# PSUM bank assignment for the four paired products of the composed linear layers, in a hand-synchronised four-layer kernel

A Trainium2 kernel in raw Bass, reviewed for correctness before it was run.

## The reference

~~~python
import numpy as np
import jax
import jax.numpy as jnp
def _softmax(x, axis=-1):
    return jax.nn.softmax(x, axis=axis)
def _gelu(x):
    return jax.nn.gelu(x, approximate=True)
def _silu(x):
    return jax.nn.silu(x)
def _sigmoid(x):
    return jax.nn.sigmoid(x)
def _layernorm(x, axis=-1, eps=1e-05):
    m = jnp.mean(x, axis=axis, keepdims=True)
    v = jnp.var(x, axis=axis, keepdims=True)
    return (x - m) / jnp.sqrt(v + eps)
def _scatter_add(tgt, idx, src, axis=0):
    return tgt.at[idx].add(src)
def _segment_sum(src, seg, n):
    return jax.ops.segment_sum(src, seg, n)
kernel_name = 'mk_cond_resid_d4_seqx_r8_8c8696'
def setup_inputs(seed: int=0):
    np.random.seed(seed)
    _w = jnp.asarray
    def _rec_inputs():
        import jax
        import jax.numpy as jnp
        _rk = jax.random.key(seed)
        x = 7.22e-05 + 1 * jax.random.normal(jax.random.fold_in(_rk, 1), (8, 256, 128), jnp.float32)
        _lenS = 256 - jax.random.randint(jax.random.fold_in(_rk, 7), (8,), 0, max(1, 256 // 4) + 1, jnp.int32)
        _lenS2 = 256 - jax.random.randint(jax.random.fold_in(_rk, 8), (8,), 0, max(1, 256 // 4) + 1, jnp.int32)
        cond_8 = jax.random.uniform(jax.random.fold_in(_rk, 11), (8, 8), jnp.float32, 0.0, 0.999837)
        return (x, cond_8)
    x, cond_8 = _rec_inputs()
    def _L0_cond_setup():
        import jax, jax.numpy as jnp
        import numpy as np
        key = jax.random.key(seed)
        k1, k2, k3, k4, k5 = jax.random.split(key, 5)
        B, N, T, O, G = (32, 32, 128, 128, 8)
        x = jax.random.normal(k1, (B, N, T), dtype=jnp.float32)
        y = jax.random.uniform(k2, (B, G), dtype=jnp.float32)
        weight = jax.random.normal(k3, (G, O, T), dtype=jnp.float32) * (1.0 / np.sqrt(T))
        mask = jax.random.uniform(k4, (O, T), dtype=jnp.float32)
        bias = jax.random.normal(k5, (O,), dtype=jnp.float32)
        return {'x': x, 'y': y, 'weight': weight, 'mask': mask, 'bias': bias}
    _L0_cond_all = _L0_cond_setup()
    _L0_cond_in = {k: v for k, v in _L0_cond_all.items() if k in ('weight', 'mask', 'bias')}
    del _L0_cond_all
    def _L1_cond_setup():
        import jax, jax.numpy as jnp
        import numpy as np
        R = 16
        ALPHA = 32.0
        SCALING = ALPHA / R
        key = jax.random.key(seed)
        ks = jax.random.split(key, 6)
        B, T, C, O, E = (16, 1500, 128, 128, 8)
        x = jax.random.normal(ks[0], (B, T, C), dtype=jnp.float32)
        w = jax.random.uniform(ks[1], (B, E), dtype=jnp.float32)
        W_base = jax.random.normal(ks[2], (O, C), dtype=jnp.float32) * 0.02
        b_base = jax.random.normal(ks[3], (O,), dtype=jnp.float32) * 0.02
        As = jax.random.normal(ks[4], (E, R, C), dtype=jnp.float32) * 0.02
        Bs = jax.random.normal(ks[5], (E, O, R), dtype=jnp.float32) * 0.02
        return {'x': x, 'w': w, 'W_base': W_base, 'b_base': b_base, 'As': As, 'Bs': Bs}
    _L1_cond_all = _L1_cond_setup()
    _L1_cond_in = {k: v for k, v in _L1_cond_all.items() if k in ('W_base', 'b_base', 'As', 'Bs')}
    del _L1_cond_all
    def _L2_cond_setup():
        import jax, jax.numpy as jnp
        import numpy as np
        TOP_K = 2
        NUM_MOE_LAYERS = 12
        def _gemma_mlp(x, gate_w, up_w, down_w):
            g = jnp.einsum('bsh,hi->bsi', x, gate_w)
            u = jnp.einsum('bsh,hi->bsi', x, up_w)
            return jnp.einsum('bsi,ih->bsh', jax.nn.gelu(g, approximate=True) * u, down_w)
        key = jax.random.key(seed)
        ks = jax.random.split(key, 8)
        B, S, H, I, E = (32, 32, 128, 512, 8)
        std = 0.02
        return {'x': jax.random.normal(ks[0], (B, S, H), jnp.float32), 'router_logits': jax.random.normal(ks[1], (B, E), jnp.float32), 'skill_gate': jax.random.normal(ks[2], (E, H, I), jnp.float32) * std, 'skill_up': jax.random.normal(ks[3], (E, H, I), jnp.float32) * std, 'skill_down': jax.random.normal(ks[4], (E, I, H), jnp.float32) * std, 'shared_gate': jax.random.normal(ks[5], (H, I), jnp.float32) * std, 'shared_up': jax.random.normal(ks[6], (H, I), jnp.float32) * std, 'shared_down': jax.random.normal(ks[7], (I, H), jnp.float32) * std}
    _L2_cond_all = _L2_cond_setup()
    _L2_cond_in = {k: v for k, v in _L2_cond_all.items() if k in ('skill_gate', 'skill_up', 'skill_down', 'shared_gate', 'shared_up', 'shared_down')}
    del _L2_cond_all
    def _L3_cond_setup():
        import jax, jax.numpy as jnp
        import numpy as np
        B, S, D = (16, 256, 128)
        E, H = (8, 256)
        key = jax.random.key(seed)
        ks = jax.random.split(key, 8)
        scale = 0.02
        x = jax.random.normal(ks[0], (B, S, D), dtype=jnp.float32)
        opcode_onehot = jax.random.uniform(ks[1], (B, E), dtype=jnp.float32)
        W_up = jax.random.normal(ks[2], (E, H, D), dtype=jnp.float32) * scale
        b_up = jnp.zeros((E, H), dtype=jnp.float32)
        W_gate = jax.random.normal(ks[3], (E, H, D), dtype=jnp.float32) * scale
        b_gate = jnp.zeros((E, H), dtype=jnp.float32)
        W_down = jax.random.normal(ks[4], (E, D, H), dtype=jnp.float32) * scale
        b_down = jnp.zeros((E, D), dtype=jnp.float32)
        return {'x': x, 'opcode_onehot': opcode_onehot, 'W_up': W_up, 'b_up': b_up, 'W_gate': W_gate, 'b_gate': b_gate, 'W_down': W_down, 'b_down': b_down}
    _L3_cond_all = _L3_cond_setup()
    _L3_cond_in = {k: v for k, v in _L3_cond_all.items() if k in ('W_up', 'b_up', 'W_gate', 'b_gate', 'W_down', 'b_down')}
    del _L3_cond_all
    return {'x': x, 'cond_8': cond_8, 'L0_cond_weight': _L0_cond_in['weight'], 'L0_cond_mask': _L0_cond_in['mask'], 'L0_cond_bias': _L0_cond_in['bias'], 'L1_cond_W_base': _L1_cond_in['W_base'], 'L1_cond_b_base': _L1_cond_in['b_base'], 'L1_cond_As': _L1_cond_in['As'], 'L1_cond_Bs': _L1_cond_in['Bs'], 'L2_cond_skill_gate': _L2_cond_in['skill_gate'], 'L2_cond_skill_up': _L2_cond_in['skill_up'], 'L2_cond_skill_down': _L2_cond_in['skill_down'], 'L2_cond_shared_gate': _L2_cond_in['shared_gate'], 'L2_cond_shared_up': _L2_cond_in['shared_up'], 'L2_cond_shared_down': _L2_cond_in['shared_down'], 'L3_cond_W_up': _L3_cond_in['W_up'], 'L3_cond_b_up': _L3_cond_in['b_up'], 'L3_cond_W_gate': _L3_cond_in['W_gate'], 'L3_cond_b_gate': _L3_cond_in['b_gate'], 'L3_cond_W_down': _L3_cond_in['W_down'], 'L3_cond_b_down': _L3_cond_in['b_down']}
def reference(x, cond_8, L0_cond_weight, L0_cond_mask, L0_cond_bias, L1_cond_W_base, L1_cond_b_base, L1_cond_As, L1_cond_Bs, L2_cond_skill_gate, L2_cond_skill_up, L2_cond_skill_down, L2_cond_shared_gate, L2_cond_shared_up, L2_cond_shared_down, L3_cond_W_up, L3_cond_b_up, L3_cond_W_gate, L3_cond_b_gate, L3_cond_W_down, L3_cond_b_down):
    import jax
    import jax.numpy as jnp
    def _L0_cond_ref(x, y, weight, mask, bias):
        import jax, jax.numpy as jnp
        import numpy as np
        masked_w = weight * mask[None, :, :]
        w_bot = jnp.einsum('bg,got->bot', y, masked_w)
        return jnp.einsum('bnt,bot->bno', x, w_bot) + bias
    def _L1_cond_ref(x, w, W_base, b_base, As, Bs):
        import jax, jax.numpy as jnp
        import numpy as np
        R = 16
        ALPHA = 32.0
        SCALING = ALPHA / R
        out = jnp.einsum('btc,oc->bto', x, W_base) + b_base
        h = jnp.einsum('btc,erc->bter', x, As)
        lora = jnp.einsum('bter,eor,be->bto', h, Bs, w)
        return out + lora * SCALING
    def _L2_cond_ref(x, router_logits, skill_gate, skill_up, skill_down, shared_gate, shared_up, shared_down):
        import jax, jax.numpy as jnp
        import numpy as np
        TOP_K = 2
        NUM_MOE_LAYERS = 12
        def _gemma_mlp(x, gate_w, up_w, down_w):
            g = jnp.einsum('bsh,hi->bsi', x, gate_w)
            u = jnp.einsum('bsh,hi->bsi', x, up_w)
            return jnp.einsum('bsi,ih->bsh', jax.nn.gelu(g, approximate=True) * u, down_w)
        B = x.shape[0]
        E = skill_gate.shape[0]
        rw = jax.nn.softmax(router_logits.astype(jnp.float32), axis=-1)
        w, sel = jax.lax.top_k(rw, TOP_K)
        w = w / w.sum(axis=-1, keepdims=True)
        w = w.astype(x.dtype)
        scale = 1.0 / NUM_MOE_LAYERS
        w = scale * w + (1.0 - scale) * jax.lax.stop_gradient(w)
        dense_w = jnp.zeros((B, E), x.dtype).at[jnp.arange(B)[:, None], sel].add(w)
        def step(acc, params):
            g, u, d, we = params
            return (acc + we[:, None, None] * _gemma_mlp(x, g, u, d), None)
        out, _ = jax.lax.scan(step, jnp.zeros_like(x), (skill_gate, skill_up, skill_down, dense_w.T))
        out = out + _gemma_mlp(x, shared_gate, shared_up, shared_down)
        return out
    def _L3_cond_ref(x, opcode_onehot, W_up, b_up, W_gate, b_gate, W_down, b_down):
        import jax, jax.numpy as jnp
        import numpy as np
        B, S, D = (16, 256, 128)
        E, H = (8, 256)
        expert = jnp.argmax(opcode_onehot, axis=-1)
        wu, bu = (W_up[expert], b_up[expert])
        wg, bg = (W_gate[expert], b_gate[expert])
        wd, bd = (W_down[expert], b_down[expert])
        up = jnp.einsum('bsd,bhd->bsh', x, wu) + bu[:, None, :]
        gate = jnp.einsum('bsd,bhd->bsh', x, wg) + bg[:, None, :]
        hidden = jax.nn.silu(up) * gate
        out = jnp.einsum('bsh,bdh->bsd', hidden, wd) + bd[:, None, :]
        return out
    x = x + _L0_cond_ref(x, cond_8, L0_cond_weight, L0_cond_mask, L0_cond_bias)
    x = x + _L1_cond_ref(x, cond_8, L1_cond_W_base, L1_cond_b_base, L1_cond_As, L1_cond_Bs)
    x = x + _L2_cond_ref(x, cond_8, L2_cond_skill_gate, L2_cond_skill_up, L2_cond_skill_down, L2_cond_shared_gate, L2_cond_shared_up, L2_cond_shared_down)
    x = x + _L3_cond_ref(x, cond_8, L3_cond_W_up, L3_cond_b_up, L3_cond_W_gate, L3_cond_b_gate, L3_cond_W_down, L3_cond_b_down)
    return x
_drawn_inputs = setup_inputs
def setup_inputs(seed=0):
    import zlib
    import numpy as np
    out = dict(_drawn_inputs(seed))
    spreads = {'L3_cond_b_up': (0.0, 0.8), 'L3_cond_b_gate': (0.0, 0.8), 'L3_cond_b_down': (0.0, 0.322)}
    factors = {'L1_cond_b_base': 4.871,
     'L2_cond_skill_gate': 3.502,
     'L2_cond_skill_up': 3.439,
     'L2_cond_skill_down': 3.378,
     'L3_cond_W_up': 3.686,
     'L3_cond_W_gate': 3.691,
     'L3_cond_W_down': 3.583,
     'L2_cond_shared_gate': 2.737,
     'L2_cond_shared_down': 2.678}
    for name, (base, spread) in spreads.items():
        noise = np.random.default_rng([zlib.crc32(name.encode()), seed]).standard_normal(out[name].shape)
        drawn = base * np.exp(spread * noise) if base else spread * noise
        out[name] = jnp.asarray(drawn.astype(out[name].dtype))
    for name, factor in factors.items():
        out[name] = (out[name] * factor).astype(out[name].dtype)
    return out
~~~

## The kernel before

This version failed with a data race:

~~~text
PsumBankConflict: PSUM bank conflict (core 0): DVE READ(up0) and the earlier PE WRITE(up0) both use PSUM bank 2, partitions 0-31, and nothing orders them: the earlier instruction is PE instruction #22 and engine DVE is only synchronized with PE instructions through #20. Two engines may not access one 2048-byte PSUM bank within the same 32-partition quadrant at the same time, reads included and whether or not their bytes overlap (here partitions 0-127 on PE and 0-127 on DVE): the bank is one single-ported RAM per partition and the hardware does not arbitrate. On trn2 the NEFF runs to completion and NRT reports TRAINIUM_NC_ERROR_TYPE_PSUM_COLLISION (NRT_EXEC_COMPLETED_WITH_ERR, code 1004), a colliding read can return corrupted data and a colliding Activation or DVE write is mostly dropped; measured for every pairing of a PE write, an Activation read or write and a DVE read or write in one block, clean across quadrants and across banks. Order the two with a semaphore wait, or put them on different banks. (neuron-cc's scheduler fences such pairs, in a pass concourse does not run; Tile serializes the accesses to each PSUM bank.)
Prior Instruction I-115 :  PE Matmult out=[dt.float32@up0_set+384:[[512, 128], [1, 128]]] in=[dt.float32@r1_b_set+384:[[1024, 128], [1, 128]], dt.float32@w0_b_set+384:[[1024, 128], [1, 128]]] start_tensor_calc=True stop_tensor_calc=True tile_size=(128, 128) tile_position=(0, 0)  update:S[m_sum]++1
[cut]
~~~

~~~python
from contextlib import ExitStack
import numpy as np
import concourse.bass as bass
from concourse import mybir
F32 = mybir.dt.float32
F32R = mybir.dt.float32r
I32 = mybir.dt.int32
ALU = mybir.AluOpType
ACT = mybir.ActivationFunctionType
AX_X = mybir.AxisListType.X
P = 128
B, S, D = 8, 256, 128
E = 8
RANK = 16
LORA_SCALE = 32.0 / RANK
I_MOE = 512
H_L3 = 256
TOKENS = B * S
PAIR = 2 * S
PAIRS = B // 2
SLAB = 3 * 256
SLAB_GU = 512
HALVES = I_MOE // 256
SLABS_EXPERTS = E * HALVES
SLABS_L3 = E
SHARED_AT = (SLABS_EXPERTS + SLABS_L3) * SLAB
SLABS = SLABS_EXPERTS + SLABS_L3 + HALVES
MOE_LAYER_SCALE = 1.0 / 12
TBLK = D // RANK
UNITS_SHARED = PAIRS * 4
UNITS_ROUTED = B * 4
PREPS = UNITS_ROUTED + B
R0 = UNITS_SHARED
T0 = UNITS_SHARED + UNITS_ROUTED
W_SLOTS = 4
DMA = 16
C_BLOCK = 0
C_DELTA = C_BLOCK + E
C_RANK = C_DELTA + RANK
C_IDENT = C_RANK + E
C_COLS = C_IDENT + P
def build(nc, xT, cond, consts, w_l0, lin, vecs, slabs, outT):
    with ExitStack() as ctx:
        def sb(name, shape, dt=F32):
            return ctx.enter_context(nc.sbuf_tensor(name, shape, dt))
        def bank(name):
            return ctx.enter_context(nc.psum_tensor(name, [P, 512], F32))
        def sem(name):
            return ctx.enter_context(nc.semaphore(name))
        w_all = sb("w_all", [P, SLABS * SLAB])
        x_in = sb("x_in", [P, TOKENS])
        cond_sb = sb("cond_sb", [P, B, E])
        const_sb = sb("const_sb", [P, C_COLS])
        w_l0_sb = sb("w_l0_sb", [P, TBLK, P])
        lin_sb = sb("lin_sb", [P, 4, P])
        vec_sb = sb("vec_sb", [P, 2 + 5 * E])
        block_of = const_sb[:, C_BLOCK:C_BLOCK + E]
        delta = const_sb[:, C_DELTA:C_DELTA + RANK]
        rank_e = const_sb[:, C_RANK:C_RANK + E]
        ident = const_sb[:, C_IDENT:C_IDENT + P]
        mask, lora_a, lora_bT, w_baseT = (lin_sb[:, k, :] for k in range(4))
        bias_l0, bias_l1 = vec_sb[:, 0:1], vec_sb[:, 1:2]
        bias_l3 = vec_sb[:, 2:].rearrange("p (k e) -> p k e", e=E)
        cond_blk = sb("cond_blk", [P, B, E])
        cond_row = sb("cond_row", [P, B])
        y_diag = sb("y_diag", [P, B, RANK])
        lora_bw = sb("lora_bw", [P, B, P])
        base_i = sb("base_i", [P, P])
        w0_b = sb("w0_b", [P, B, P])
        r1_b = sb("r1_b", [P, B, P])
        m_b = sb("m_b", [P, B, P])
        c_b = sb("c_b", [P, B])
        x_res = sb("x_res", [P, TOKENS])
        x_hi = sb("x_hi", [P, TOKENS], F32R)
        x_lo = sb("x_lo", [P, TOKENS], F32R)
        top1 = sb("top1", [P, B])
        shifted = sb("shifted", [P, B, E])
        expd = sb("expd", [P, B, E])
        exp_sum = sb("exp_sum", [P, B])
        probs = sb("probs", [P, B, E])
        hit = sb("hit", [P, 2, B, E])
        key = sb("key", [P, B, E])
        first = sb("first", [P, 2, B])
        one_hot = sb("one_hot", [P, 2, B, E])
        rest = sb("rest", [P, B, E])
        top2 = sb("top2", [P, B])
        picked = sb("picked", [P, 2, B, E])
        w_pick = sb("w_pick", [P, 2, B])
        w_sum = sb("w_sum", [P, B])
        w_norm = sb("w_norm", [P, 2, B])
        w_part = sb("w_part", [P, 2, B])
        w_route = sb("w_route", [P, 2 * B])
        slab_at = sb("slab_at", [1, PREPS], I32)
        bias_prod = sb("bias_prod", [P, 5, B, E])
        bias_b = sb("bias_b", [P, 5, B])
        sh_hi = sb("sh_hi", [P, HALVES * SLAB], F32R)
        sh_lo = sb("sh_lo", [P, HALVES * SLAB], F32R)
        w_hi = sb("w_hi", [P, W_SLOTS, SLAB], F32R)
        w_lo = sb("w_lo", [P, W_SLOTS, SLAB], F32R)
        h_act = sb("h_act", [P, 2, 512])
        h_full = sb("h_full", [P, 2, 512])
        h_hi = sb("h_hi", [P, 2, 512], F32R)
        h_lo = sb("h_lo", [P, 2, 512], F32R)
        gate_ps = [bank("gate0"), bank("gate1")]
        up_ps = [bank("up0"), bank("up1")]
        acc_ps = [bank("acc0"), bank("acc1")]
        spare = [bank("spare0"), bank("spare1")]
        d_small, d_lin, d_w_l0, d_x, d_shared, d_experts, d_l3 = (
            sem(n) for n in ("d_small", "d_lin", "d_w_l0", "d_x", "d_shared", "d_experts", "d_l3"))
        d_out = sem("d_out")
        dve_step = sem("dve_step")
        y_ready, bw_ready = sem("y_ready"), sem("bw_ready")
        w0_sum, lora_sum = sem("w0_sum"), sem("lora_sum")
        w0_ready, r1_ready = sem("w0_ready"), sem("r1_ready")
        m_sum, m_ready = sem("m_sum"), sem("m_ready")
        c_sum, c_ready = sem("c_sum"), sem("c_ready")
        x2_sum, x2_ready, x2_hi, x2_lo = sem("x2_sum"), sem("x2_ready"), sem("x2_hi"), sem("x2_lo")
        shift_ready, exp_ready, table_ready = sem("shift_ready"), sem("exp_ready"), sem("table_ready")
        sh_hi_ready, sh_lo_ready = sem("sh_hi_ready"), sem("sh_lo_ready")
        gate_ready, up_ready = sem("gate_ready"), sem("up_ready")
        act_done, prod_done = sem("act_done"), sem("prod_done")
        h_hi_done, h_lo_done = sem("h_hi_done"), sem("h_lo_done")
        down_done, acc_read = sem("down_done"), sem("acc_read")
        gu_hi_done, gu_lo_done = sem("gu_hi_done"), sem("gu_lo_done")
        wd_hi_done, wd_lo_done = sem("wd_hi_done"), sem("wd_lo_done")
        x3_hi, x3_lo = sem("x3_hi"), sem("x3_lo")
        block = ctx.enter_context(nc.Block())
        def rows(ap, b):
            return ap.unsqueeze(1).to_broadcast([P, b, ap.shape[-1]])
        @block.sync
        def _(sp):
            sp.dma_start(cond_sb[:, :, :], cond.unsqueeze(0).to_broadcast([P, B, E])).then_inc(d_small, DMA)
            sp.dma_start(lin_sb[:, :, :], lin).then_inc(d_lin, DMA)
            sp.dma_start(w_l0_sb[:, :, :], w_l0).then_inc(d_w_l0, DMA)
            sp.dma_start(x_in[:, :], xT).then_inc(d_x, DMA)
            sp.dma_start(w_all[:, SHARED_AT:], slabs[:, SHARED_AT:]).then_inc(d_shared, DMA)
            for e in range(E):
                at = slice(e * HALVES * SLAB, (e + 1) * HALVES * SLAB)
                sp.dma_start(w_all[:, at], slabs[:, at]).then_inc(d_experts, DMA)
            for e in range(0, E, 2):
                at = slice((SLABS_EXPERTS + e) * SLAB, (SLABS_EXPERTS + e + 2) * SLAB)
                sp.dma_start(w_all[:, at], slabs[:, at]).then_inc(d_l3, DMA)
            for b in range(B):
                sp.wait_ge(acc_read, PAIRS + B + b + 1)
                sp.dma_start(outT[:, b * S:(b + 1) * S], x_in[:, b * S:(b + 1) * S]).then_inc(d_out, DMA)
            sp.wait_ge(d_out, B * DMA)
        @block.tensor
        def _(pe):
            def mm(out, lhsT, rhs, start, stop):
                return nc.tensor.matmul(out, lhsT, rhs, start=start, stop=stop)
            def split_product(out, a_hi, a_lo, b_hi, b_lo, start=True, stop=True):
                mm(out, a_hi, b_hi, start, False)
                mm(out, a_lo, b_hi, False, False)
                return mm(out, a_hi, b_lo, False, stop)
            pe.wait_ge(y_ready, 1)
            pe.wait_ge(d_w_l0, DMA)
            for k in range(TBLK):
                at = (k % 4) * P
                last = mm(spare[k // 4][:, at:at + P], w_l0_sb[:, k, :],
                          y_diag[:].rearrange("p b t -> p (b t)"), True, True)
                if k % 4 == 3:
                    last.then_inc(w0_sum, 1)
            for k in range(2):
                pe.wait_ge(bw_ready, k + 1)
                mm(gate_ps[k][:], lora_a, lora_bw[:, 4 * k:4 * k + 4, :].rearrange("p b o -> p (b o)"),
                   True, True).then_inc(lora_sum, 1)
            pe.wait_ge(r1_ready, 2)
            for b in range(B):
                last = mm(acc_ps[1][:, b:b + 1], r1_b[:, b, :], bias_l0, True, True)
            last.then_inc(c_sum, 1)
            pe.wait_ge(w0_ready, 2)
            for b in range(B):
                at = (b % 4) * P
                last = mm(up_ps[b // 4][:, at:at + P], w0_b[:, b, :], r1_b[:, b, :], True, True)
                if b % 2 == 1:
                    last.then_inc(m_sum, 1)
            pe.wait_ge(d_x, DMA)
            def x2(p):
                pe.wait_ge(m_ready, p + 1)
                if p >= 2:
                    pe.wait_ge(x2_ready, p - 1)
                for k in range(2):
                    b = 2 * p + k
                    last = mm(spare[p % 2][:, k * S:(k + 1) * S], m_b[:, b, :],
                              x_in[:, b * S:(b + 1) * S], True, True)
                last.then_inc(x2_sum, 1)
            def banks_free(u, first_use):
                if not first_use:
                    pe.wait_ge(act_done, u - 1)
                    pe.wait_ge(prod_done, u - 1)
            def shared_up(p, c, first_use=False):
                u = 4 * p + c
                banks_free(u, first_use)
                at = (c // 2) * SLAB + (c % 2) * P
                tok = bass.ds(p * PAIR, PAIR)
                for out, off, done in ((gate_ps[c % 2], 0, gate_ready), (up_ps[c % 2], 256, up_ready)):
                    w = slice(at + off, at + off + P)
                    split_product(out[:], sh_hi[:, w], sh_lo[:, w], x_hi[:, tok], x_lo[:, tok]).then_inc(done, 1)
            def hidden_split(u):
                pe.wait_ge(h_hi_done, u + 1)
                pe.wait_ge(h_lo_done, u + 1)
            def shared_down(p, c, first_use=False):
                u = 4 * p + c
                hidden_split(u)
                if c == 0 and not first_use:
                    pe.wait_ge(acc_read, p)
                at = (c // 2) * SLAB + SLAB_GU + (c % 2) * P
                w = slice(at, at + P)
                split_product(acc_ps[0][:], sh_hi[:, w], sh_lo[:, w], h_hi[:, c % 2, :], h_lo[:, c % 2, :],
                              c == 0, c == 3).then_inc(down_done, 1)
            def slab_up(u, q, slot, b):
                banks_free(u, False)
                pe.wait_ge(gu_hi_done, q + 1)
                pe.wait_ge(gu_lo_done, q + 1)
                tok = bass.ds(b * S, S)
                for out, off, done in ((gate_ps[slot % 2], 0, gate_ready), (up_ps[slot % 2], 256, up_ready)):
                    for c in range(2):
                        w = slice(off + c * P, off + (c + 1) * P)
                        last = split_product(out[:, c * S:(c + 1) * S], w_hi[:, slot, w], w_lo[:, slot, w],
                                             x_hi[:, tok], x_lo[:, tok])
                    last.then_inc(done, 1)
            def slab_down(u, q, slot, acc, start, stop):
                hidden_split(u)
                pe.wait_ge(wd_hi_done, q + 1)
                pe.wait_ge(wd_lo_done, q + 1)
                for c in range(2):
                    w = slice(SLAB_GU + c * P, SLAB_GU + (c + 1) * P)
                    h = slice(c * S, (c + 1) * S)
                    last = split_product(acc[:, 0:S], w_hi[:, slot, w], w_lo[:, slot, w],
                                         h_hi[:, slot % 2, h], h_lo[:, slot % 2, h],
                                         start and c == 0, stop and c == 1)
                last.then_inc(down_done, 1)
            def routed_down(b, j):
                if j == 0:
                    pe.wait_ge(acc_read, PAIRS + b)
                slab_down(R0 + 4 * b + j, 4 * b + j, j, acc_ps[0], j == 0, j == 3)
            x2(0)
            x2(1)
            pe.wait_ge(m_ready, PAIRS)
            pe.wait_ge(x2_hi, 1)
            pe.wait_ge(x2_lo, 1)
            for c in range(4):
                pe.wait_ge(sh_hi_ready, c // 2 + 1)
                pe.wait_ge(sh_lo_ready, c // 2 + 1)
                shared_up(0, c, first_use=c < 2)
                if c < 2:
                    x2(c + 2)
                if c >= 2:
                    shared_down(0, c - 2, first_use=True)
            with pe.Fori(1, PAIRS) as p:
                pe.wait_ge(x2_hi, p + 1)
                pe.wait_ge(x2_lo, p + 1)
                for c in range(4):
                    shared_up(p, c)
                    shared_down(p if c >= 2 else p - 1, (c + 2) % 4)
            for j in range(4):
                slab_up(R0 + j, j, j, 0)
                if j < 2:
                    shared_down(PAIRS - 1, j + 2)
                else:
                    routed_down(0, j - 2)
            with pe.Fori(1, B) as b:
                for j in range(4):
                    slab_up(R0 + 4 * b + j, 4 * b + j, j, b)
                    routed_down(b if j >= 2 else b - 1, (j + 2) % 4)
            def l3_down(t):
                pe.wait_ge(acc_read, PAIRS + B + t - 1 if t else PAIRS + B)
                slab_down(T0 + t, UNITS_ROUTED + t, t % 4, acc_ps[t % 2], True, True)
            for t in range(B):
                pe.wait_ge(x3_hi, t + 1)
                pe.wait_ge(x3_lo, t + 1)
                slab_up(T0 + t, UNITS_ROUTED + t, t % 4, t)
                if t < 2:
                    routed_down(B - 1, t + 2)
                else:
                    l3_down(t - 2)
            l3_down(B - 2)
            l3_down(B - 1)
        @block.scalar
        def _(act):
            act.dma_start(const_sb[:, :], consts).then_inc(d_small, DMA)
            act.dma_start(vec_sb[:, :], vecs).then_inc(d_small, DMA)
            act.wait_ge(shift_ready, 1)
            nc.scalar.activation(expd[:], shifted[:], ACT.Exp).then_inc(exp_ready, 1)
            act.wait_ge(d_shared, DMA)
            for k in range(HALVES):
                at = slice(k * SLAB, (k + 1) * SLAB)
                nc.scalar.activation(sh_hi[:, at], w_all[:, SHARED_AT + k * SLAB:SHARED_AT + (k + 1) * SLAB],
                                     ACT.Copy).then_inc(sh_hi_ready, 1)
            act.wait_ge(c_ready, 1)
            def x2(p):
                act.wait_ge(x2_sum, p + 1)
                for b in (2 * p, 2 * p + 1):
                    last = nc.scalar.activation(x_res[:, b * S:(b + 1) * S],
                                                spare[p % 2][:, (b % 2) * S:(b % 2 + 1) * S],
                                                ACT.Identity, bias=c_b[:, b:b + 1])
                last.then_inc(x2_ready, 1)
                act.wait_ge(x2_ready, p + 1)
                at = slice(p * PAIR, (p + 1) * PAIR)
                nc.scalar.activation(x_hi[:, at], x_res[:, at], ACT.Copy).then_inc(x2_hi, 1)
            x2(0)
            def gelu(u, k):
                act.wait_ge(gate_ready, u + 1)
                if not (isinstance(u, int) and u < 2):
                    act.wait_ge(prod_done, u - 1)
                nc.scalar.activation(h_act[:, k, :], gate_ps[k][:], ACT.Gelu_apprx_tanh).then_inc(act_done, 1)
            def round_h(u, k):
                act.wait_ge(prod_done, u + 1)
                if not (isinstance(u, int) and u < 2):
                    act.wait_ge(down_done, u - 1)
                nc.scalar.activation(h_hi[:, k, :], h_full[:, k, :], ACT.Copy).then_inc(h_hi_done, 1)
            def round_gate_up(q):
                slot = q % 4 if isinstance(q, int) else q[1]
                q = q if isinstance(q, int) else q[0]
                at = act.value_load(slab_at[0:1, bass.ds(q, 1)], min_val=0, max_val=SHARED_AT - SLAB)
                if not (isinstance(q, int) and q < 4):
                    act.wait_ge(up_ready, q + R0 - 3)
                nc.scalar.activation(w_hi[:, slot, 0:SLAB_GU], w_all[:, bass.ds(at, SLAB_GU)],
                                     ACT.Copy).then_inc(gu_hi_done, 1)
            def round_down(q):
                slot = q % 4 if isinstance(q, int) else q[1]
                q = q if isinstance(q, int) else q[0]
                at = act.value_load(slab_at[0:1, bass.ds(q, 1)], min_val=0, max_val=SHARED_AT - SLAB)
                if not (isinstance(q, int) and q < 4):
                    act.wait_ge(down_done, q + R0 - 3)
                nc.scalar.activation(w_hi[:, slot, SLAB_GU:], w_all[:, bass.ds(at + SLAB_GU, SLAB - SLAB_GU)],
                                     ACT.Copy).then_inc(wd_hi_done, 1)
            def round_x3(b):
                act.wait_ge(acc_read, PAIRS + b + 1)
                at = bass.ds(b * S, S)
                nc.scalar.activation(x_hi[:, at], x_res[:, at], ACT.Copy).then_inc(x3_hi, 1)
            gelu(0, 0)
            for c in range(1, 4):
                x2(c)
                round_h(c - 1, (c - 1) % 2)
                gelu(c, c % 2)
            with act.Fori(1, PAIRS - 1) as p:
                for c in range(4):
                    round_h(4 * p + c - 1, (c - 1) % 2)
                    gelu(4 * p + c, c % 2)
            act.wait_ge(table_ready, 1)
            act.wait_ge(d_experts, E * DMA)
            for c in range(4):
                u = 4 * (PAIRS - 1) + c
                round_h(u - 1, (u - 1) % 2)
                gelu(u, u % 2)
                if c >= 1:
                    round_gate_up(c - 1)
                if c == 3:
                    round_down(0)
            def routed_batch(b, static):
                for j in range(4):
                    u = R0 + 4 * b + j
                    round_h(u - 1, (j - 1) % 2)
                    gelu(u, j % 2)
                    round_gate_up(4 * b + j + 3 if static else (4 * b + j + 3, (j + 3) % 4))
                    round_down(4 * b + j + 1 if static else (4 * b + j + 1, (j + 1) % 4))
                    if j == 2 and not static:
                        round_x3(b - 1)
            routed_batch(0, True)
            act.wait_ge(d_l3, E // 2 * DMA)
            with act.Fori(1, B) as b:
                routed_batch(b, False)
            for t in range(B):
                u = T0 + t
                round_h(u - 1, (u - 1) % 2)
                act.wait_ge(gate_ready, u + 1)
                act.wait_ge(prod_done, u - 1)
                for c in range(2):
                    last = nc.scalar.activation(h_act[:, t % 2, c * S:(c + 1) * S],
                                                gate_ps[t % 2][:, c * S:(c + 1) * S], ACT.Silu,
                                                bias=bias_b[:, c, t:t + 1])
                last.then_inc(act_done, 1)
                if UNITS_ROUTED + t + 3 < PREPS:
                    round_gate_up(UNITS_ROUTED + t + 3)
                if UNITS_ROUTED + t + 1 < PREPS:
                    round_down(UNITS_ROUTED + t + 1)
                if t == 2:
                    round_x3(B - 1)
            round_h(T0 + B - 1, (B - 1) % 2)
        @block.gpsimd
        def _(pool):
            for p in range(1, PAIRS):
                pool.wait_ge(x2_hi, p + 1)
                at = slice(p * PAIR, (p + 1) * PAIR)
                nc.gpsimd.tensor_tensor(x_lo[:, at], x_res[:, at], x_hi[:, at].bitcast(F32),
                                        ALU.subtract).then_inc(x2_lo, 1)
            def lo_down(q, slot):
                at = pool.value_load(slab_at[0:1, bass.ds(q, 1)], min_val=0, max_val=SHARED_AT - SLAB)
                pool.wait_ge(wd_hi_done, q + 1)
                nc.gpsimd.tensor_tensor(w_lo[:, slot, SLAB_GU:], w_all[:, bass.ds(at + SLAB_GU, SLAB - SLAB_GU)],
                                        w_hi[:, slot, SLAB_GU:].bitcast(F32), ALU.subtract).then_inc(wd_lo_done, 1)
            def lo_x3(b):
                pool.wait_ge(x3_hi, b + 1)
                at = bass.ds(b * S, S)
                nc.gpsimd.tensor_tensor(x_lo[:, at], x_res[:, at], x_hi[:, at].bitcast(F32),
                                        ALU.subtract).then_inc(x3_lo, 1)
            pool.wait_ge(table_ready, 1)
            pool.wait_ge(d_experts, E * DMA)
            for q in range(5):
                lo_down(q, q % 4)
            pool.wait_ge(d_l3, E // 2 * DMA)
            with pool.Fori(1, B) as b:
                for j in range(4):
                    lo_down(4 * b + j + 1, (j + 1) % 4)
                    if j == 2:
                        lo_x3(b - 1)
            for q in range(UNITS_ROUTED + 1, PREPS):
                lo_down(q, q % 4)
                if q == UNITS_ROUTED + 3:
                    lo_x3(B - 1)
        @block.vector
        def _(dve):
            V = nc.vector
            steps = [0]
            def then(ins):
                steps[0] += 1
                ins.then_inc(dve_step, 1)
                dve.wait_ge(dve_step, steps[0])
            def over_e(ap):
                return ap.unsqueeze(2).to_broadcast([P, B, E])
            def choose():
                then(V.tensor_tensor(hit[:, 0], cond_sb[:], over_e(top1[:]), ALU.is_equal))
                then(V.tensor_tensor(key[:], hit[:, 0], rows(rank_e, B), ALU.mult))
                then(V.tensor_reduce(first[:, 0], key[:], AX_X, ALU.max))
                then(V.tensor_tensor(one_hot[:, 0], rows(rank_e, B), over_e(first[:, 0]), ALU.is_equal))
                then(V.scalar_tensor_tensor(rest[:], one_hot[:, 0], -3.0e38, cond_sb[:], ALU.mult, ALU.add))
                then(V.tensor_reduce(top2[:], rest[:], AX_X, ALU.max))
                then(V.tensor_tensor(hit[:, 1], rest[:], over_e(top2[:]), ALU.is_equal))
                then(V.tensor_tensor(key[:], hit[:, 1], rows(rank_e, B), ALU.mult))
                then(V.tensor_reduce(first[:, 1], key[:], AX_X, ALU.max))
                then(V.tensor_tensor(one_hot[:, 1], rows(rank_e, B), over_e(first[:, 1]), ALU.is_equal))
            def weigh():
                dve.wait_ge(exp_ready, 1)
                then(V.tensor_reduce(exp_sum[:], expd[:], AX_X, ALU.add))
                then(V.reciprocal(exp_sum[:], exp_sum[:]))
                then(V.tensor_tensor(probs[:], expd[:], over_e(exp_sum[:]), ALU.mult))
                for k in range(2):
                    then(V.tensor_tensor(picked[:, k], probs[:], one_hot[:, k], ALU.mult))
                then(V.tensor_reduce(w_pick[:], picked[:], AX_X, ALU.add))
                then(V.tensor_tensor(w_sum[:], w_pick[:, 0], w_pick[:, 1], ALU.add))
                then(V.reciprocal(w_sum[:], w_sum[:]))
                then(V.tensor_tensor(w_norm[:], w_pick[:], rows(w_sum[:], 2), ALU.mult))
                then(V.tensor_scalar(w_part[:], w_norm[:], 1.0 - MOE_LAYER_SCALE, None, ALU.mult))
                then(V.scalar_tensor_tensor(w_route[:].rearrange("p (b k) -> p k b", k=2), w_norm[:],
                                            MOE_LAYER_SCALE, w_part[:], ALU.mult, ALU.add))
            def tabulate():
                table = slab_at[0:1, 0:UNITS_ROUTED].rearrange("p (b k h) -> p k b h", k=2, h=HALVES)
                for k in range(2):
                    for h in range(HALVES):
                        V.tensor_scalar(table[:, k, :, h], first[0:1, k], -float(HALVES * SLAB),
                                        float((E * HALVES + h) * SLAB), ALU.mult, ALU.add)
                V.tensor_scalar(slab_at[0:1, UNITS_ROUTED:], first[0:1, 0], -float(SLAB),
                                float((SLABS_EXPERTS + E) * SLAB), ALU.mult, ALU.add).then_inc(table_ready, 1)
            def choose_biases():
                for k in range(5):
                    last = V.tensor_tensor(bias_prod[:, k], rows(bias_l3[:, k], B), one_hot[:, 0], ALU.mult)
                then(last)
                then(V.tensor_reduce(bias_b[:], bias_prod[:], AX_X, ALU.add))
            dve.wait_ge(d_small, 3 * DMA)
            then(V.tensor_tensor(cond_blk[:], cond_sb[:], rows(block_of, B), ALU.mult))
            then(V.tensor_reduce(cond_row[:], cond_blk[:], AX_X, ALU.add))
            V.tensor_tensor(y_diag[:], cond_row[:].unsqueeze(2).to_broadcast([P, B, RANK]),
                            rows(delta, B), ALU.mult).then_inc(y_ready, 1)
            then(V.tensor_reduce(top1[:], cond_sb[:], AX_X, ALU.max))
            V.tensor_tensor(shifted[:], cond_sb[:], over_e(top1[:]), ALU.subtract).then_inc(shift_ready, 1)
            choose()
            dve.wait_ge(d_lin, DMA)
            for k in range(2):
                bb = slice(4 * k, 4 * k + 4)
                V.scalar_tensor_tensor(lora_bw[:, bb], rows(lora_bT, 4), LORA_SCALE,
                                       cond_row[:, bb].unsqueeze(2).to_broadcast([P, 4, P]),
                                       ALU.mult, ALU.mult).then_inc(bw_ready, 1)
            then(V.tensor_tensor(base_i[:], ident, w_baseT, ALU.add))
            for k in range(2):
                dve.wait_ge(w0_sum, k + 1)
                kk = slice(4 * k, 4 * k + 4)
                V.tensor_tensor(
                    w0_b[:].rearrange("o b (k t) -> o k b t", t=RANK)[:, kk],
                    spare[k][:].rearrange("o (k b t) -> o k b t", k=4, t=RANK),
                    mask.rearrange("o (k t) -> o k t", t=RANK)[:, kk].unsqueeze(2).to_broadcast([P, 4, B, RANK]),
                    ALU.mult).then_inc(w0_ready, 1)
            for k in range(2):
                dve.wait_ge(lora_sum, k + 1)
                V.tensor_tensor(r1_b[:, 4 * k:4 * k + 4, :], gate_ps[k][:].rearrange("c (b o) -> c b o", b=4),
                                rows(base_i[:], 4), ALU.add).then_inc(r1_ready, 1)
            dve.wait_ge(c_sum, 1)
            V.tensor_scalar(c_b[:], acc_ps[1][:, 0:B], bias_l1, None, ALU.add).then_inc(c_ready, 1)
            dve.wait_ge(r1_ready, 2)
            for k in range(PAIRS):
                dve.wait_ge(m_sum, k + 1)
                bb = slice(2 * k, 2 * k + 2)
                V.tensor_tensor(m_b[:, bb, :],
                                up_ps[k // 2][:, (k % 2) * 2 * P:(k % 2 + 1) * 2 * P].rearrange(
                                    "c (b o) -> c b o", b=2),
                                r1_b[:, bb, :], ALU.add).then_inc(m_ready, 1)
            def lo_shared(k):
                at = slice(k * SLAB, (k + 1) * SLAB)
                dve.wait_ge(sh_hi_ready, k + 1)
                V.tensor_tensor(sh_lo[:, at], w_all[:, SHARED_AT + k * SLAB:SHARED_AT + (k + 1) * SLAB],
                                sh_hi[:, at].bitcast(F32), ALU.subtract).then_inc(sh_lo_ready, 1)
            dve.wait_ge(d_shared, DMA)
            lo_shared(0)
            dve.wait_ge(x2_hi, 1)
            V.tensor_tensor(x_lo[:, 0:PAIR], x_res[:, 0:PAIR], x_hi[:, 0:PAIR].bitcast(F32),
                            ALU.subtract).then_inc(x2_lo, 1)
            lo_shared(1)
            def lo_h(u, k):
                dve.wait_ge(h_hi_done, u + 1)
                if not (isinstance(u, int) and u < 2):
                    dve.wait_ge(down_done, u - 1)
                V.tensor_tensor(h_lo[:, k, :], h_full[:, k, :], h_hi[:, k, :].bitcast(F32),
                                ALU.subtract).then_inc(h_lo_done, 1)
            def product(u, k, weight=None):
                dve.wait_ge(act_done, u + 1)
                dve.wait_ge(up_ready, u + 1)
                if weight is None:
                    ins = V.tensor_tensor(h_full[:, k, :], h_act[:, k, :], up_ps[k][:], ALU.mult)
                else:
                    ins = V.scalar_tensor_tensor(h_full[:, k, :], h_act[:, k, :], weight, up_ps[k][:],
                                                 ALU.mult, ALU.mult)
                ins.then_inc(prod_done, 1)
            def add_acc(at, n, down):
                dve.wait_ge(down_done, down)
                V.tensor_tensor(x_res[:, bass.ds(at, n)], acc_ps[0][:, 0:n], x_res[:, bass.ds(at, n)],
                                ALU.add).then_inc(acc_read, 1)
            def lo_gate_up(q, slot):
                at = dve.value_load(slab_at[0:1, bass.ds(q, 1)], min_val=0, max_val=SHARED_AT - SLAB)
                dve.wait_ge(gu_hi_done, q + 1)
                V.tensor_tensor(w_lo[:, slot, 0:SLAB_GU], w_all[:, bass.ds(at, SLAB_GU)],
                                w_hi[:, slot, 0:SLAB_GU].bitcast(F32), ALU.subtract).then_inc(gu_lo_done, 1)
            product(0, 0)
            for c in range(1, 4):
                lo_h(c - 1, (c - 1) % 2)
                product(c, c % 2)
                if c == 1:
                    tabulate()
                if c == 2:
                    weigh()
                if c == 3:
                    choose_biases()
            def shared_pair(p, last):
                for c in range(4):
                    u = 4 * p + c
                    lo_h(u - 1, (c - 1) % 2)
                    if c == 1:
                        add_acc((p - 1) * PAIR, PAIR, 4 * p)
                    product(u, c % 2)
                    if last and c >= 1:
                        lo_gate_up(c - 1, c - 1)
            with dve.Fori(1, PAIRS - 1) as p:
                shared_pair(p, False)
            dve.wait_ge(table_ready, 1)
            dve.wait_ge(d_experts, E * DMA)
            shared_pair(PAIRS - 1, True)
            def routed_batch(b, start):
                for j in range(4):
                    u = R0 + 4 * b + j
                    lo_h(u - 1, (j - 1) % 2)
                    if j == 1:
                        if start:
                            add_acc((PAIRS - 1) * PAIR, PAIR, R0)
                        else:
                            add_acc((b - 1) * S, S, R0 + 4 * b)
                    product(u, j % 2, w_route[:, bass.ds(2 * b + j // 2, 1)])
                    lo_gate_up(4 * b + j + 3, (j + 3) % 4)
            routed_batch(0, True)
            dve.wait_ge(d_l3, E // 2 * DMA)
            with dve.Fori(1, B) as b:
                routed_batch(b, False)
            def finish(t):
                dve.wait_ge(down_done, T0 + t + 1)
                at = slice(t * S, (t + 1) * S)
                V.scalar_tensor_tensor(x_in[:, at], acc_ps[t % 2][:, 0:S], bias_b[:, 4, t:t + 1], x_res[:, at],
                                       ALU.add, ALU.add).then_inc(acc_read, 1)
            for t in range(B):
                u = T0 + t
                lo_h(u - 1, (u - 1) % 2)
                if t == 1:
                    add_acc((B - 1) * S, S, T0)
                if t >= 2:
                    finish(t - 2)
                dve.wait_ge(act_done, u + 1)
                dve.wait_ge(up_ready, u + 1)
                for c in range(2):
                    at = slice(c * S, (c + 1) * S)
                    last = V.scalar_tensor_tensor(h_full[:, t % 2, at], up_ps[t % 2][:, at],
                                                  bias_b[:, 2 + c, t:t + 1], h_act[:, t % 2, at],
                                                  ALU.add, ALU.mult)
                last.then_inc(prod_done, 1)
                if UNITS_ROUTED + t + 3 < PREPS:
                    lo_gate_up(UNITS_ROUTED + t + 3, (t + 3) % 4)
            lo_h(T0 + B - 1, (B - 1) % 2)
            finish(B - 2)
            finish(B - 1)
def constants():
    p = np.arange(P)
    c = np.zeros((P, C_COLS), np.float32)
    c[:, C_BLOCK:C_BLOCK + E] = p[:, None] // RANK == np.arange(E)
    c[:, C_DELTA:C_DELTA + RANK] = p[:, None] % RANK == np.arange(RANK)
    c[:, C_RANK:C_RANK + E] = E - np.arange(E)
    c[:, C_IDENT:] = np.eye(P)
    return c
def kernel(x, cond_8, L0_cond_weight, L0_cond_mask, L0_cond_bias, L1_cond_W_base, L1_cond_b_base,
           L1_cond_As, L1_cond_Bs, L2_cond_skill_gate, L2_cond_skill_up, L2_cond_skill_down,
           L2_cond_shared_gate, L2_cond_shared_up, L2_cond_shared_down, L3_cond_W_up, L3_cond_b_up,
           L3_cond_W_gate, L3_cond_b_gate, L3_cond_W_down, L3_cond_b_down):
    import concourse.bacc as bacc
    from concourse.bass_utils import run_bass_kernel_spmd
    a = np.asarray
    cat = np.concatenate
    def moe_slabs(gate, up, down):
        n = gate.shape[0]
        cols = [w.reshape(n, D, HALVES, 256).transpose(1, 0, 2, 3) for w in (gate, up)]
        rows = down.reshape(n, HALVES, 2, P, D).transpose(3, 0, 1, 2, 4).reshape(P, n, HALVES, 2 * D)
        return cat([*cols, rows], axis=3).reshape(P, n * HALVES * SLAB)
    up3, gate3 = (a(w).transpose(2, 0, 1) for w in (L3_cond_W_up, L3_cond_W_gate))
    down3 = a(L3_cond_W_down).transpose(2, 0, 1).reshape(2, P, E, D).transpose(1, 2, 0, 3).reshape(P, E, 2 * D)
    slabs = cat([
        moe_slabs(a(L2_cond_skill_gate), a(L2_cond_skill_up), a(L2_cond_skill_down)),
        cat([up3, gate3, down3], axis=2).reshape(P, E * SLAB),
        moe_slabs(a(L2_cond_shared_gate)[None], a(L2_cond_shared_up)[None], a(L2_cond_shared_down)[None]),
    ], axis=1)
    w_l0 = a(L0_cond_weight).reshape(E, D, TBLK, RANK).transpose(0, 3, 2, 1).reshape(P, TBLK, D)
    lin = np.stack([a(L0_cond_mask), a(L1_cond_As).reshape(P, D),
                    a(L1_cond_Bs).transpose(0, 2, 1).reshape(P, D), a(L1_cond_W_base).T], axis=1)
    chunks = [a(v).reshape(E, 2, P).transpose(2, 1, 0).reshape(P, 2 * E) for v in (L3_cond_b_up, L3_cond_b_gate)]
    vecs = cat([a(L0_cond_bias)[:, None], a(L1_cond_b_base)[:, None], *chunks, a(L3_cond_b_down).T], axis=1)
    data = {
        "xT": a(x).transpose(2, 0, 1).reshape(P, TOKENS), "cond": a(cond_8), "consts": constants(),
        "w_l0": w_l0, "lin": lin, "vecs": vecs, "slabs": slabs,
    }
    data = {k: np.ascontiguousarray(v) for k, v in data.items()}
    nc = bacc.Bacc("TRN2", target_bir_lowering=False, num_devices=1)
    args = {k: nc.dram_tensor(k, v.shape, F32, kind="ExternalInput").ap() for k, v in data.items()}
    outT = nc.dram_tensor("outT", (P, TOKENS), F32, kind="ExternalOutput").ap()
    build(nc, outT=outT, **args)
    r = run_bass_kernel_spmd(nc, [data], core_ids=[0])
    got = r.results[0]["outT"]
    return np.ascontiguousarray(got.reshape(P, B, S).transpose(1, 2, 0))
~~~

## The change

Layers 0 and 1 are folded into one matrix per batch, M = (I + W0ᵀ)·R1. The tensor engine multiplies W0 by R1 two batches at a time, and the vector engine adds R1 and writes `m_b`. The change gives each pair its own PSUM bank through `m_banks = [*up_ps, *gate_ps]`, so the vector engine can drain pair k while the tensor engine writes pair k+1. The gate banks are idle by then, because their LoRA sums have already been taken into `r1_b`.

~~~diff
--- before.py
+++ after.py
@@ -104,8 +104,9 @@
         gate_ps = [bank("gate0"), bank("gate1")]
         up_ps = [bank("up0"), bank("up1")]
         acc_ps = [bank("acc0"), bank("acc1")]
         spare = [bank("spare0"), bank("spare1")]
+        m_banks = [*up_ps, *gate_ps]
         d_small, d_lin, d_w_l0, d_x, d_shared, d_experts, d_l3 = (
             sem(n) for n in ("d_small", "d_lin", "d_w_l0", "d_x", "d_shared", "d_experts", "d_l3"))
         d_out = sem("d_out")
         dve_step = sem("dve_step")
@@ -169,10 +170,10 @@
                 last = mm(acc_ps[1][:, b:b + 1], r1_b[:, b, :], bias_l0, True, True)
             last.then_inc(c_sum, 1)
             pe.wait_ge(w0_ready, 2)
             for b in range(B):
-                at = (b % 4) * P
-                last = mm(up_ps[b // 4][:, at:at + P], w0_b[:, b, :], r1_b[:, b, :], True, True)
+                at = (b % 2) * P
+                last = mm(m_banks[b // 2][:, at:at + P], w0_b[:, b, :], r1_b[:, b, :], True, True)
                 if b % 2 == 1:
                     last.then_inc(m_sum, 1)
             pe.wait_ge(d_x, DMA)
             def x2(p):
@@ -490,10 +491,9 @@
             for k in range(PAIRS):
                 dve.wait_ge(m_sum, k + 1)
                 bb = slice(2 * k, 2 * k + 2)
                 V.tensor_tensor(m_b[:, bb, :],
-                                up_ps[k // 2][:, (k % 2) * 2 * P:(k % 2 + 1) * 2 * P].rearrange(
-                                    "c (b o) -> c b o", b=2),
+                                m_banks[k][:, 0:2 * P].rearrange("c (b o) -> c b o", b=2),
                                 r1_b[:, bb, :], ALU.add).then_inc(m_ready, 1)
             def lo_shared(k):
                 at = slice(k * SLAB, (k + 1) * SLAB)
                 dve.wait_ge(sh_hi_ready, k + 1)
~~~

## The check

The check is the build for the chip, then a run in the instruction-level simulator with its race detector on. The run must end, and the outputs must be finite and agree with the reference within bounds. The ways it can end:

A. it passes
B. a data race: two accesses to the same memory (SBUF, PSUM or DRAM) that nothing orders, a PSUM bank conflict among them
C. a semaphore race: a wait that different increments can meet, or an increment or clear that is not ordered with a wait and can change what the wait sees
D. deadlock or hang: instructions wait on each other for ever, whether the build finds the cycle, the simulator stops, or the run times out
E. NaN or inf turns up in an output or on the way
F. wrong values: finite, but they differ from the reference by more than the check allows
G. a read of memory that was never written or still holds another tile's data, or an access out of bounds
H. the build refuses the kernel: no space, an operand or instruction that the hardware rules do not allow, or a check of the builder such as low-precision accumulation
I. the chip stops the program with an error

## The review, before the run

**The reported conflict.** The error named PE #22, batch 3 at `up0+384`, against the DVE read of pair 0, ordered only through #20. Pairs 0 and 1 shared `up0`. Now pairs 0, 1, 2 and 3 use `up0`, `up1`, `gate0` and `gate1`. DVE waits `m_sum >= k+1` and reads only `m_banks[k][:, 0:2 * P]`. PE does not return to that bank in this phase. The Trainium skill's PSUM page asks for order per bank and quadrant, and separate banks meet that.

**New use of the gate banks.**
- Before: they hold LoRA sums, read by the DVE op that increments `r1_ready`. PE runs `pe.wait_ge(r1_ready, 2)` before any M product.
- After: `shared_up(0, 0)` overwrites gate0 and up0. `pe.wait_ge(m_ready, PAIRS)` comes first, so all four drains are finished.
- Columns: producer `(b % 2) * P` and consumer `b=2` agree. Each product is a single start/stop matmul, so a second start in the bank clears bits and keeps data.

**Code the earlier run did not reach.**
- Spare banks: `x2(2)` and `x2(3)` reuse them after `x2_ready >= 1` and `>= 2`. The W0 reads were closed by `w0_ready >= 2`.
- `x2_lo` has two incrementers, DVE once and Pool three times. Pool's first needs `x2_hi >= 2`. ACT gives that after `gelu(0, 0)`, which needs `gate_ready` 1, which PE issues after its own `x2_lo >= 1`. Only DVE can meet that wait.
- Gate/up reuse: `banks_free(u)` waits for `act_done` and `prod_done` at u-1, meaning unit u-2 has been read. Parity matches the bank index in all phases.
- `acc0`: `acc_read` reaches 4 after the pairs, 12 after the routed batches and 20 at the end. `routed_down` waits `PAIRS + b`. `l3_down(t)` waits `PAIRS + B + t - 1`, which is `finish(t-2)` on the same bank. Output DMAs wait for 13 to 20.
- Weight slots: `round_gate_up(q)` waits `up_ready >= q+13`, and `round_down(q)` waits `down_done >= q+13`. Both mean unit 16+q-4. PE had waited for the lo halves, so DVE and Pool reads of `w_hi` are finished too.
- Prep counts: ACT and DVE issue gate/up preps 3 + 32 + 5 = 40. ACT issues down preps 1 + 32 + 7 = 40, and Pool 5 + 28 + 7 = 40.
- Table loads all follow `table_ready`. The largest offset is 23·768 = 17664, equal to `max_val`. The L3 slabs are first read inside the loops after `d_l3 >= 64`.
- `x_hi`/`x_lo` rewrite for layer 3: ACT has passed a later `gate_ready`, so the old batch's reads are over. Pool follows `x3_hi`.

**Deadlock.** The steady order is PE up(u), down(u-2); ACT round(u-1), gelu(u); DVE lo(u-1), product(u). Each wait points to work already issued. `add_acc` needs down(4p-1), which PE issues after up(4p+1), and that up needs only product(4p-1). At the tail, `finish(t-2)` needs `l3_down(t-2)`, which needs product(t-2) and earlier preps.

**Same-engine hazards.** The skill's Vector engine page warns that a pipeline drain does not cover read-after-write. The small DVE chain waits on `dve_step`. `r1_b` is read after `dve.wait_ge(r1_ready, 2)`. `x_res` on ACT is read after `x2_ready`. `h_full` reaches `lo_h` through ACT's `h_hi_done`.

**Numerics and layout.** M, the bias row, the slab order (b, k, h), routing weights and L3 bias chunks match the reference. The hi/lo split drops only the lo·lo term. Lowest-index tie-breaking follows from `E - arange(E)`. Build limits are unchanged: eight banks and roughly 191 KiB of SBUF per partition.

**Least trust.** `product(u)` overwrites `h_full[k]`, which `lo_h(u-2)` read on DVE. ACT's read is closed by `h_hi_done`. DVE's own read is closed only by program order. This is write-after-read on DVE, and it is likely to be accepted.

Chances: A 80%, B 6%, C 3%, D 3%, E 1%, F 4%, G 1%, H 1%, I 1%.
Forecast: A.

## The result

The version passed the check.

## Why

**The fault and its removal.** The earlier run settles which pair collided. Counting PE matmuls from one, the W0 products are 8, the LoRA sums 2 and the bias column 8, so the M products start at #19. Batch 1 is then #20 and batch 3 is #22. The tool named #22 at `up0+384` and said DVE was ordered only through #20. In the old code, `at = (b % 4) * P` and `up_ps[b // 4]` put pairs 0 and 1 both in `up0`. The first `m_sum` increment let DVE read pair 0 while PE was still writing pair 1.

Now `m_banks[b // 2]` gives the four pairs `up0`, `up1`, `gate0` and `gate1`. There are four `m_sum` increments, at b = 1, 3, 5 and 7, and DVE waits for 1 to 4. PE fills a bank before its increment and does not return to it during this phase.

**Why the gate banks are free.** DVE reads the LoRA sums out of them in the two instructions that increment `r1_ready`. PE issues `pe.wait_ge(r1_ready, 2)` before any M product.

Some other candidates would not be free. With the spare banks for pairs 2 and 3, `x2(0)` would write `spare[0]` after `m_ready` reached only 1, with pair 2 perhaps undrained. With `acc1`, nothing makes PE wait for `c_ready` before the M products, so a product there could meet the `c_b` read. Both are not run.

**The next user of the four banks.** `shared_up(0, 0)` writes `gate0` and `up0`. Before it stands `pe.wait_ge(m_ready, PAIRS)`, which covers all four drains. The waits inside `x2(0)` and `x2(1)` reach only 2, so they do not cover pairs 2 and 3.

**Columns.** Producer and consumer moved together: `at = (b % 2) * P` against `m_banks[k][:, 0:2 * P]`. Had the reader kept its old offset of `(k % 2) * 2 * P`, pair 1 would have read columns 256 to 511 of `up1`, which nothing had written. Pair 3 would have read old LoRA sums in `gate1`, finite and wrong. That is not run.

**Starts within one bank.** The two products of a pair each use start and stop in the same bank. The second start clears written-bits but keeps data, and nothing accumulates there.

**The rest of the kernel.** The earlier run stopped in the M phase, so only this pass covers the later phases.
- `acc_read` reaches 4, 12 and 20, and the waits in `routed_down`, `l3_down` and the output loop match.
- The up and down preps each come to 40.
- `x2_lo` has two incrementers. Pool's first needs `x2_hi` at 2. ACT gives that only after `gelu(0, 0)`, which needs PE to have passed `pe.wait_ge(x2_lo, 1)`.
- `product(u)` overwrites the half of `h_full` that `lo_h(u-2)` read. DVE never waits on `h_lo_done`. In most units the separation rests on a chain of waits: `lo_h(u-1)` waits for an `h_hi_done` that follows the end of `product(u-1)`, and `lo_h(u-2)` stands before `product(u-1)` on DVE. Where `add_acc` or `finish(t-2)` stands before `product(u)`, its `down_done` wait covers `lo_h(u-2)` too. The detector accepted that.

**Not settled.** No run leaves out a single wait, so which lines are strictly needed is reasoning from the code. For example, `pe.wait_ge(x2_lo, 1)` also follows all four drains through DVE's program order. The pass gives no error margin and no timing.

## On a chip

A simulator pass does not show that the chip's activation functions give the same values, and `Exp`, Gelu and Silu all lie on this path. By the code, the overwrite of `h_full` after `lo_h` rests in most units on DVE finishing `lo_h(u-2)` no later than `product(u-1)`, which program order alone gives. How float32r products round on the chip rests on nothing shown.

## The review in hindsight

The forecast was right. The deciding step was to read the tool's #22 and #20 as batches 3 and 1 of a shared bank, then to follow the gate banks both backwards to `pe.wait_ge(r1_ready, 2)` and forwards to `pe.wait_ge(m_ready, PAIRS)`. That closes the main risk the change itself adds: borrowing banks that had an earlier reader and have a later writer.

It also checked that the write offset and the read slice changed together, and it counted `acc_read` and the preps through phases the earlier run had not reached. The place it trusted least, the overwrite of `h_full`, was accepted by the run, as it said. Its "only by program order" is a little too strong: the `down_done` waits in `add_acc` and `finish` order some of these overwrites, and elsewhere `lo_h(u-1)` waits until `product(u-1)` has ended.

## What to carry to other kernels

When a fix for a PSUM conflict moves data to other banks, check each borrowed bank in both directions: the wait that proves its last reader or writer finished, and the wait that holds back its next one. Order is needed per bank and quadrant, so disjoint columns in one bank do not let one engine drain while another writes. Check that the producer's offset and the consumer's slice move together. A run that stopped early says nothing about later phases, so count their semaphores as well.
